# A change to a kernel

A Trainium2 kernel in raw Bass. Each change is traced through the code before it is run; then its result is given, and at the end why.

## The inputs

From the reference program:

~~~python
kernel_name = 'mk_gps_d1_gnn_r16_6ddc1e'
~~~

The reference program's inputs, by name, type and shape:

~~~text
x: float32 [6250, 256]
src: int32 [100000]
dst: int32 [100000]
L0_gnn_W1: float32 [256, 256]
L0_gnn_b1: float32 [256]
L0_gnn_W2: float32 [256, 256]
L0_gnn_att_src: float32 [256]
L0_gnn_att_dst: float32 [256]
L0_gnn_b2: float32 [256]
L0_mix_w_qkv: float32 [1536, 256]
L0_mix_w_out: float32 [256, 512]
L0_mix_b_out: float32 [256]
L0_ffn_Wg: float32 [256, 8]
L0_ffn_bg: float32 [8]
L0_ffn_W1: float32 [8, 256, 512]
L0_ffn_b1: float32 [8, 512]
L0_ffn_W2: float32 [8, 512, 256]
L0_ffn_b2: float32 [8, 256]
~~~

## The kernel

This version passes the check below. Parts that the changes do not touch are left out, as marked.

~~~python
import concourse.bass as bass
from concourse import mybir
from contextlib import ExitStack
F32 = mybir.dt.float32
BF16 = mybir.dt.bfloat16
I32 = mybir.dt.int32
ALU = mybir.AluOpType
ACT = mybir.ActivationFunctionType
AX = mybir.AxisListType
P = 128
N, D, E = 6250, 256, 100000
NB = 50
# ... lines 13 to 15 left out
TG = 7
TP = TG * P
NT = 784
GV = 8
NV = 832
NG = NV // GV
W = D + 2
HEADS, DH = 8, 64
INNER = HEADS * DH
NE, HID = 8, 512
# ... lines 26 to 32 left out
TB = 5
TT = TB * P
class Steps:
    def __init__(self, eng, sem, pace):
        self.eng, self.sem, self.pace, self.n, self.base = eng, sem, pace, 0, 0
    def add(self, ins):
        ins.then_inc(self.sem, 1)
        self.n += 1
    def last(self, plain=False):
        if self.n or not isinstance(self.base, int):
            hold(self.eng, self.sem, self.base + self.n, self.pace, plain)
    def loop(self, done, per):
        self.outer = (self.base, self.n, per)
        self.base, self.n = self.base + self.n + done * per, 0
    def end(self, bodies):
        base, n, per = self.outer
        assert self.n == per, (self.n, per)
        self.base, self.n = base, n + bodies * per
def hold(eng, sem, value, pace, plain=False):
    eng.wait_ge(sem, value)
    if not isinstance(value, int) and not plain:
        eng.sem_inc(pace, 1)
def layernorm(v, st, src, pitch, X, stats, sm, mean, rstd, act_root, root_done, apply=True):
# ... lines 56 to 81 left out
    with v.Fori(0, NB // TB) as i:
        for k in range(TB):
            ins = v.tensor_scalar(X[:, bass.ds(i * (TB * XP) + k * XP, D)],
                                  src[:, bass.ds(i * (TB * pitch) + k * pitch, D)], mean[:, bass.ds(i * TB + k, 1)], rstd[:, bass.ds(i * TB + k, 1)],
                                  ALU.subtract, ALU.mult)
        st.loop(i, 1)
        st.add(ins)
    st.end(NB // TB)
# ... lines 90 to 92 left out
def program(nc, x, src, dst, gW1, gb1, gW2, att_s, att_d, gb2, w_qkv, w_out, b_out, Wg, bg, fW1, fb1, fW2, fb2, out):
    ctx = ExitStack()
    def dram(name, shape, dt=F32):
        return nc.dram_tensor(name, shape, dt, kind="Internal").ap()
# ... lines 97 to 104 stand in the diff
    wm_rows = dram("wm_rows", (TP, 2 * P))
    ad_edge = dram("ad_edge", (TP * P + NP, 1))
    XS = dram("XS", (NTL * P, W))
    YS = dram("YS", ((2 * NP + NTL * P), D))
    with ctx:
# ... lines 110 to 117 left out
            def sem(name):
                sems.append(nc.alloc_semaphore(name=name))
                return sems[-1]
            return sem
        sb, pb, sem = mk(ctx)
        X = sb("X", [P, NB * XP])
        ACC = sb("ACC", [P, NB * W])
        ident = sb("ident", [P, P])
        iota_f = sb("iota_f", [P, P])
# ... lines 127 to 131 left out
        pace = {n: sem("pace_" + n) for n in ("act", "pe", "dve", "pool", "sp")}
        Xb = X[:, :].rearrange("p (b d) -> p b d", d=XP)
        Ab = ACC[:, :].rearrange("p (b d) -> p b d", d=W)
        edges = ctx.enter_context(ExitStack())
        sb, pb, sem = mk(edges)
        idx = sb("idx", [P, TP], I32)
        rel = sb("rel", [P, TP])
        blkv = sb("blkv", [1, TP], I32)
        tvI = sb("tvI", [P, TG], I32)
        blkS = sb("blkS", [P, TP], BF16)
        start = sb("start", [P, NB], I32)
        io_b = sb("io_b", [P, NB], BF16)
        with ExitStack() as sc:
            sb, pb, _ = mk(sc)
# ... lines 146 to 150 left out
            sT = sb("sT", [P, TG, P], I32)
            dT = sb("dT", [P, TG, P], I32)
            dF = sb("dF", [P, TG, P])
            sF = sb("sF", [P, TG, P])
            sE = sb("sE", [P, TP], I32)
# ... lines 156 to 167 stand in the diff
            tv = sb("tv", [P, TG])
# ... lines 169 to 197 stand in the diff
            e_in = sem("a_e_in")
            written = sem("a_written")
            tiles_out = sem("a_tiles_out")
            rows_in = sem("a_rows_in")
            ends_ready = sem("a_ends_ready")
            tv_ready = sem("a_tv_ready")
            bv_out = sem("a_bv_out")
            gathered = sem("a_gathered")
# ... lines 206 to 213 stand in the diff
            steps = sem("a_steps")
            low_ready = sem("a_low_ready")
            block = sc.enter_context(nc.Block())
            parts = NB // TB // 2
            def table_rows(eng, scale, i, first, sems):
                for k in range(TB):
                    ins = scale(ACC[:, bass.ds(i * (TB * W) + (first + k) * W, D)],
                                X[:, bass.ds(i * (TB * XP) + (first + k) * XP, D)],
                                dinv[:, bass.ds(i * TB + first + k, 1)])
                ins.then_inc(sems, 1)
            @block.gpsimd
            def _(g):
                g.memset(ident[:, :], 0.0).then_inc(consts, 1)
                g.iota(iota_f[:, :], [[1, P]], base=0, channel_multiplier=0,
# ... lines 228 to 250 stand in the diff
                for a, to in ((src, sT), (dst, dT)):
                    whole = (TG - 1) * P * P
                    left = (E - whole) // P
                    sp.dma_start(to[:, 0:TG - 1, :], a[0:whole].rearrange("(g t p) -> t g p", p=P, t=P)).then_inc(e_in, 16)
# ... lines 255 to 269 stand in the diff
                sp.dma_start(low_s.rearrange("(g t p) -> t g p", t=P, p=P), lowsB[:, :, :]).then_inc(written, 16)
                sp.wait_ge(a_blank, 1)
                sp.dma_start(ad_edge.rearrange("(p f) o -> p (f o)", p=P), blank[:, :]).then_inc(written, 16)
                sp.wait_ge(tv_ready, 2)
                sp.dma_start(blk_row.rearrange("(g t) -> t g", t=P), bvI[:, :], allow_slow_non_contiguous=True).then_inc(bv_out, 16)
                sp.wait_ge(bv_out, 80)
                sp.dma_start(blkv[:, :], blk_row.unsqueeze(0)).then_inc(bv_out, 16)
                for k in range(parts):
                    for j in range(2):
                        sp.wait_ge(y_ready[j], k + 1)
                        b = (j * parts + k) * TB
                        sp.dma_start(node_rows(table1)[:, b:b + TB, :], Ab[:, b:b + TB, 0:D]).then_inc(written, 16)
# ... lines 282 to 284 left out
            def _(a):
                body = slice(0, FULL * P)
# ... lines 287 to 293 left out
                with a.Fori(0, NB // TB) as i:
                    for k in range(TB):
                        rows_x = X[:, bass.ds(i * (TB * XP) + k * XP, D)]
                        ins = a.activation(rows_x, rows_x, ACT.Identity, bias=shift[:, bass.ds(i * TB + k, 1)],
                                           scale=rstd[:, bass.ds(i * TB + k, 1)])
                    ins.then_inc(normed, 1)
                a.wait_ge(root_in, 2)
                a.activation(sm[:, 1, :], sm[:, 0, :], ACT.Sqrt).then_inc(root_out, 1)
                a.wait_ge(normed, NB // TB)
                a.wait_ge(dinv_ready, 1)
                with a.Fori(0, parts) as i:
# ... lines 305 to 334 stand in the diff
                v.memset(Xb[:, FULL:NB, :], 0.0).then_inc(padded, 1)
# ... lines 336 to 348 stand in the diff
                st.last()
                v.tensor_copy(endF[:, 0:2, :], endI[:, :, :]).then_inc(ends_ready, 1)
                st.add(v.tensor_scalar(lowI[:, :, :], sT[:, :, :], P - 1, None, ALU.bitwise_and))
                st.last()
# ... lines 353 to 371 stand in the diff
                st.last()
                v.wait_ge(x_in, 32)
                layernorm(v, st, X, XP, X, stats, sm, mean[:, :], rstd[:, :], root_in, root_out, apply=False)
# ... lines 375 to 381 stand in the diff
                st.last()
                st.add(v.memset(dq[:, :], 0.0))
                st.last()
                st.add(v.tensor_tensor_scan(vs[:, :], tmp[:, :], dq[:, :], 0.0, ALU.add, ALU.add))
                st.last()
                st.add(v.tensor_tensor(vs[:, :], vs[:, :], tmp[:, :], ALU.subtract))
                st.last()
                st.add(v.tensor_tensor(tmp[:, :], rows[:, 0, :], vs[:, :], ALU.subtract))
                st.last()
                st.add(v.tensor_copy(dq[:, 0:1], tmp[:, 0:1]))
                st.add(v.tensor_tensor(dq[:, 1:TP], tmp[:, 1:TP], tmp[:, 0:TP - 1], ALU.subtract))
                st.last()
                for k in range(TG):
                    s = viota[:, k:k + 1]
                    st.add(v.tensor_scalar(tmp[:, :], vs[:, :], s, None, ALU.is_le, ALU.add,
                                           accum_out=tv[:, k:k + 1]))
                    st.add(v.scalar_tensor_tensor(rows[:, 0, :], vs[:, :], s, dq[:, :], ALU.is_le, ALU.mult,
                                                  accum_out=bv[:, k:k + 1]))
# ... lines 400 to 403 left out
                v.tensor_copy(tvI[:, :], tv[:, :]).then_inc(tv_ready, 1)
                st.add(v.tensor_scalar(tmp[:, 0:TG], bv[:, :], float(NB - 1), None, ALU.min))
                st.last()
# ... lines 407 to 455 stand in the diff
                st.last()
                st.last()
                v.sem_inc(dinv_ready, 1)
                v.wait_ge(normed, NB // TB)
                with v.Fori(0, parts) as i:
                    table_rows(v, lambda to, rows_x, d: v.tensor_scalar(to, rows_x, d, None, ALU.mult), i,
                               parts * TB, y_ready[1])
                st.last()
        def skewed(eng, stages, n=NB):
            lag = len(stages) - 1
            first = lag + lag % 2 + 2
            for step in range(first):
                for j, f in enumerate(stages):
                    if step >= j:
                        f(step - j, (step - j) % 2)
            with eng.Fori(first // 2, n // 2) as i:
                for h in range(2):
                    for j, f in enumerate(stages):
# ... lines 474 to 483 left out
        class Slots:
            def __init__(self, sc, tag, slots, table):
                sb, pb, sem = mk(sc)
# ... lines 487 to 504 left out
        def aggregate(slots, weighted, side=None):
# ... lines 506 to 509 left out
            def rounds(eng, body, name):
                before, make, after = side[name] if side else (None, lambda eng: [], None)
# ... lines 512 to 537 left out
            with ExitStack() as sc:
                sb, pb, sem = mk(sc)
# ... lines 540 to 552 left out
                def _(a):
                    a.wait_ge(extra, 1)
                    def fill(s, at):
                        if weighted:
                            a.copy(G[:, s, :, D + 1], ME[:, at])
                        a.copy(ring[:, s, :], idx[:, at]).then_inc(idx_ready, 1)
# ... lines 559 to 599 left out
                def _(v):
                    v.memset(G[:, :, :, D:W], 1.0).then_inc(extra, 1)
                    v.sem_inc(added, banks)
                    def onehots(s, at):
                        for k in range(GV):
                            if weighted:
                                ins = v.tensor_scalar(S[:, s % 2, k, :], iota_f[:, :], rel[:, at(k)], WE[:, at(k)],
                                                      ALU.is_equal, ALU.mult)
                            else:
                                ins = v.tensor_scalar(S[:, s % 2, k, :], iota_f[:, :], rel[:, at(k)], None,
                                                      ALU.is_equal)
                        ins.then_inc(onehot, 1)
                    onehots(0, lambda k: slice(k, k + 1))
                    regs = [v.alloc_register(name=f"{tag}block{k}") for k in range(GV)]
                    def body(g, step):
                        for s in range(SLOTS):
                            onehots(s + 1, lambda k: bass.ds(g * (SLOTS * GV) + (s + 1) * GV + k, 1))
                            v.load(regs, blkv[0:1, bass.ds(g * (SLOTS * GV) + s * GV, GV)])
                            for k in range(GV):
# ... lines 619 to 622 left out
                                v.tensor_tensor(o, o, ps[k % banks][:, 0:W], ALU.add).then_inc(added, 1)
# ... lines 624 to 626 left out
        def linear_attention(sc):
            sb, pb, sem = mk(sc)
# ... lines 629 to 657 left out
            turned = sem("m_turned")
# ... lines 659 to 687 left out
            def pe(t):
                def turn(n, par):
# ... lines 690 to 694 left out
                    ins.then_inc(turned, 1)
# ... lines 696 to 746 left out
            def dve_before(v):
                st = Steps(v, steps, pace["dve"])
                for n, (_, _, _, to, c, f) in enumerate(turns):
                    v.wait_ge(wt, n + 1)
                    v.tensor_copy(to[:, c, f * P:(f + 1) * P], pk[:, (n % 2) * 512:(n % 2) * 512 + P]).then_inc(wc, 1)
# ... lines 752 to 799 left out
        sb, pb, sem = mk(edges)
# ... lines 801 to 803 left out
        with ExitStack() as sc:
            sb, pb, sem = mk(sc)
# ... lines 806 to 809 left out
            junk = sb("junk", [P, D])
# ... lines 811 to 820 left out
            turned = sem("c_turned")
# ... lines 822 to 831 left out
            def _(sp):
                sp.dma_start(W1[:, :, :], gW1.rearrange("(k p) n -> p k n", p=P)).then_inc(w_in, 16)
                sp.dma_start(W2[:, :, 0:D], gW2.rearrange("(k p) n -> p k n", p=P)).then_inc(w_in, 16)
                sp.dma_start(att[:, 0, :], att_s.partition_broadcast(P)).then_inc(w_in, 16)
                sp.dma_start(att[:, 1, :], att_d.partition_broadcast(P)).then_inc(w_in, 16)
# ... lines 837 to 841 left out
                sp.dma_start(node_rows(table2), Ab[:, :, 0:D]).then_inc(saved, 16)
# ... lines 843 to 845 left out
            def _(g):
                g.memset(blank[:, :], 0.0).then_inc(blanked, 1)
                g.wait_ge(blanked, 1)
                g.memset(blank[:, D:D + 1], float(1 << 20)).then_inc(blanked, 1)
            @block.vector
            def _(v):
                v.wait_ge(w_in, 80)
                for j in range(2):
                    for k in range(2):
                        if j + k:
                            v.wait_ge(w_ready, 2 * j + k)
                        v.scalar_tensor_tensor(junk[:, :], W2[:, k, 0:D], 1.0, att[:, j, :], ALU.mult, ALU.mult,
                                               accum_out=W2[:, k, D + j:D + j + 1]).then_inc(w_ready, 1)
# ... lines 859 to 884 left out
            def _(t):
                t.wait_ge(w_ready, 4)
                def turn(n, par):
# ... lines 888 to 891 left out
                    ins.then_inc(turned, 1)
# ... lines 893 to 900 left out
                def xw(n, par):
                    hold(t, h_ready, n + 1, pace["pe"])
                    reuse(t, xw_out, n, pace["pe"])
                    for k in range(2):
                        ins = t.matmul(px[par][:, 0:W], HT[:, par, k, :], W2[:, k, :], start=(k == 0), stop=(k == 1))
                    ins.then_inc(xw_done, 1)
                skewed(t, [rest_step, turn, hidden, xw])
        with ExitStack() as sc:
            sb, pb, sem = mk(sc)
            def spare(k, n=1, dt=F32):
                return ACC[:, k * TP:(k + n) * TP]
            parts = sb("d_parts", [P, 3, NB], BF16)
            rest = sb("d_rest", [P, NB])
            LR = sb("d_LR", [P, 2, GV * P], BF16)
# ... lines 915 to 921 stand in the diff
            R = spare(11)[:, 0:2 * GV * NB].rearrange("p (h k b) -> p h k b", h=2, k=GV)
            row = ACC[0:1, 12 * TP:12 * TP + 5 * P].rearrange("p (k q) -> p k q", q=P)
            rw = ACC[0:1, 13 * TP - 2 * P:13 * TP + 8 * P].rearrange("p (k q) -> p k q", q=P)
            ZM = spare(9, 2).rearrange("p (j e) -> p j e", j=2)
            WV = spare(0, 2).rearrange("p (g e) -> p g e", e=2 * P)
            Z, M = ZM[:, 0, :], ZM[:, 1, :]
            pr = [pb(f"d_pr{i}", [P, 512]) for i in range(2)]
            pt = [pb(f"d_pt{i}", [P, 512]) for i in range(2)]
            pe = pb("d_pe", [P, 512])
            consts = sem("d_consts")
# ... lines 932 to 937 left out
            turned = sem("d_turned")
            copied = [sem("d_copied_act"), sem("d_copied_dve")]
            d_in = sem("d_d_in")
# ... lines 941 to 949 left out
            cleared = sem("d_cleared")
            steps = sem("d_steps")
            block = sc.enter_context(nc.Block())
# ... lines 953 to 959 stand in the diff
                    sp.dma_start(LR[:, h, :], low_s[bass.ds(i * (2 * GV * P) + h * (GV * P), GV * P)
                                                    ].partition_broadcast(P)).then_inc(low_in[h], 16)
                load(0, 0)
                load(0, 1)
                with sp.Fori(1, half // 2) as i:
# ... lines 965 to 974 left out
            def _(g):
                g.iota(pidx[:, :], [[0, 1]], base=0, channel_multiplier=1,
                       allow_small_or_imprecise_dtypes=True).then_inc(consts, 1)
# ... lines 978 to 986 left out
                g.memset(ACC[:, 2 * TP:9 * TP], 0.0).then_inc(cleared, 1)
                g.memset(ACC[:, 11 * TP:], 0.0).then_inc(cleared, 1)
                g.wait_ge(cleared, 2)
            @block.scalar
            def _(a):
                later.first_indices(a)
                for n in range(0, TG, 2):
                    a.wait_ge(turned, n + 1)
                    a.copy(Z[:, n * P:(n + 1) * P], pt[0][:, 0:P]).then_inc(copied[0], 1)
                a.wait_ge(e_ready, 2)
                a.activation(Z, Z, ACT.Exp).then_inc(w_ready, 1)
                for n in range(0, 2 * TG, 2):
                    a.wait_ge(turned, TG + n + 1)
                    a.copy(WE[:, (n // 2) * P:(n // 2 + 1) * P], pt[0][:, 0:P]).then_inc(copied[0], 1)
            @block.tensor
            def _(t):
# ... lines 1003 to 1022 left out
                for n in range(TG):
                    if n >= 2:
                        t.wait_ge(copied[n % 2], n // 2)
                    t.transpose(pt[n % 2][:, 0:P], vals[:, n::TG], ident[:, :]).then_inc(turned, 1)
                t.wait_ge(ends_ready, 2)
                for k in range(3):
                    ins = t.transpose(pe[0:1, k * P:(k + 1) * P], ends[:, 2 + k:3 + k], ident[:, :])
                ins.then_inc(ends_turned, 1)
                t.wait_ge(carry_ready, 1)
                for k in range(3):
                    ins = t.transpose(pe[:, 384 + k:385 + k], rw[:, k, :], ident[0:1, 0:1])
                ins.then_inc(ends_turned, 1)
                t.wait_ge(gathered, 16 * TG)
                t.wait_ge(copied[0], (TG + 1) // 2)
                t.wait_ge(copied[1], TG // 2)
                for n in range(2 * TG):
                    if n >= 2:
                        t.wait_ge(copied[n % 2], ((TG + 1) // 2, TG // 2)[n % 2] + n // 2)
                    t.transpose(pt[n % 2][:, 0:P], WV[:, n // 2, (n % 2) * P:(n % 2 + 1) * P],
                                ident[:, :]).then_inc(turned, 1)
            @block.vector
            def _(v):
# ... lines 1045 to 1051 stand in the diff
                st.last()
                st.add(v.tensor_copy(ends[:, 0:1], dF[:, 0:1]))
                st.add(v.tensor_copy(ends[:, 1:2], dF[:, TP - 1:TP]))
                st.add(v.tensor_tensor(rest[:, :], AS[:, :], parts[:, 0, :], ALU.subtract))
                st.add(v.tensor_tensor(same[:, 1:TP], dF[:, 1:TP], dF[:, 0:TP - 1], ALU.is_equal))
# ... lines 1057 to 1061 left out
                st.add(v.tensor_tensor(rest[:, :], rest[:, :], parts[:, 1, :], ALU.subtract))
# ... lines 1063 to 1066 left out
                v.wait_ge(consts, 1)
                def spread(i, h):
# ... lines 1069 to 1072 left out
                    v.tensor_tensor(OB[:, h, :, :],
                                    blkS[:, bass.ds(i * (2 * GV) + h * GV, GV)].unsqueeze(2).to_broadcast([P, GV, NB]),
                                    io_b[:, :].unsqueeze(1).to_broadcast([P, GV, NB]),
                                    ALU.is_equal).then_inc(lt_ready, 1)
                def pick(i, h):
                    hold(v, r_done, i * 2 + h + 1, pace["dve"])
                    hold(v, lt_ready, i * 2 + h + 1, pace["dve"])
                    v.tensor_tensor(R[:, h, :, :], pr[h][:, 0:GV * NB].rearrange("p (k b) -> p k b", b=NB),
                                    OB[:, h, :, :], ALU.mult).then_inc(picked, 1)
# ... lines 1082 to 1093 left out
                first, last = row[:, 0, :], row[:, 1, :]
# ... lines 1095 to 1116 left out
                for n in range(1, TG, 2):
                    v.wait_ge(turned, n + 1)
                    v.tensor_copy(Z[:, n * P:(n + 1) * P], pt[1][:, 0:P]).then_inc(copied[1], 1)
                v.wait_ge(copied[0], (TG + 1) // 2)
                v.wait_ge(copied[1], TG // 2)
# ... lines 1122 to 1163 left out
                v.tensor_tensor(Z, Z, M, ALU.subtract).then_inc(e_ready, 1)
                v.wait_ge(wm_out, 32)
                v.memset(ACC[:, 9 * TP:11 * TP], 0.0)
                for n in range(1, 2 * TG, 2):
                    v.wait_ge(turned, TG + n + 1)
                    v.tensor_copy(ME[:, (n // 2) * P:(n // 2 + 1) * P], pt[1][:, 0:P]).then_inc(copied[1], 1)
                v.wait_ge(turned, 3 * TG)
# ... lines 1171 to 1173 left out
        sb, pb, sem = mk(ctx)
        wgt = sb("wgt", [P, 2, NB])
        mean, rstd = dinv, AS
        with ExitStack() as sc:
            sb, pb, sem = mk(sc)
# ... lines 1179 to 1194 left out
            rows_in = [sem("f_rows_in0"), sem("f_rows_in1")]
            taken = sem("f_taken")
            turned = sem("f_turned")
# ... lines 1198 to 1208 left out
            def _(sp):
                sp.dma_start(brow[:, 0, :], gb2.partition_broadcast(P)).then_inc(w_in, 16)
                sp.dma_start(brow[:, 1, :], b_out.partition_broadcast(P)).then_inc(w_in, 16)
                def load(n, par):
                    if not isinstance(n, int) or n >= 2:
                        hold(sp, summed, n - 1, pace["sp"])
                    for rows, to in ((table2, XW), (x_pad, XR)):
                        sp.dma_start(to[:, par, :, :], rows[bass.ds(n * (2 * P), 2 * P), :].rearrange(
                            "(b l) c -> l b c", l=P)).then_inc(rows_in[par], 16)
# ... lines 1218 to 1246 left out
            def _(t):
                def turn(n, par):
# ... lines 1249 to 1254 left out
                    ins.then_inc(turned, 1)
                def mix(n, par):
                    hold(t, xt_ready, n + 1, pace["pe"])
                    reuse(t, summed, n, pace["pe"])
                    for b in range(2):
                        to = pm[par][:, b * D:(b + 1) * D]
# ... lines 1261 to 1324 left out
        sb, pb, sem = mk(g_all)
# ... lines 1326 to 1329 left out
        with ExitStack() as sc:
            sb, pb, sem = mk(sc)
# ... lines 1332 to 1340 left out
            tri = sb("g_tri", [P, NE, NE])
# ... lines 1342 to 1356 left out
            consts = sem("g_consts")
            taken = sem("g_taken")
            turned = sem("g_turned")
# ... lines 1360 to 1369 left out
            def _(sp):
                sp.dma_start(GW[:, :, :], Wg.rearrange("(k p) e -> p k e", p=P)).then_inc(w_in, 16)
                sp.dma_start(GB[:, :], bg.unsqueeze(0)).then_inc(w_in, 16)
# ... lines 1373 to 1379 left out
            def _(g):
                g.memset(tri[:, :, :], 1.0).then_inc(consts, 1)
                g.memset(ones[:, :], 1.0).then_inc(consts, 1)
                g.memset(upper[:, :], 1.0).then_inc(consts, 1)
                g.iota(token[:, :], [[P, NB]], base=0, channel_multiplier=1,
                       allow_small_or_imprecise_dtypes=True).then_inc(consts, 1)
                g.wait_ge(consts, 4)
                g.affine_select(out=tri[:, :, :], in_=tri[:, :, :], compare_op=ALU.is_gt, fill=0.0,
                                base=0, pattern=[[-1, NE], [1, NE]], channel_multiplier=0).then_inc(consts, 1)
                g.affine_select(out=upper[:, :], in_=upper[:, :], compare_op=ALU.is_gt, fill=0.0,
                                base=0, pattern=[[1, P]], channel_multiplier=-1).then_inc(consts, 1)
# ... lines 1391 to 1410 left out
            def _(t):
                t.wait_ge(w_in, 32)
                t.wait_ge(consts, 6)
                def turn(n, par):
# ... lines 1415 to 1420 left out
                    ins.then_inc(turned, 1)
                def gate(n, par):
                    hold(t, xt_ready, n + 1, pace["pe"])
                    reuse(t, sc_ready, n, pace["pe"])
                    for b in range(2):
                        to = pg[par][:, b * NE:(b + 1) * NE]
# ... lines 1427 to 1436 left out
            def _(v):
# ... lines 1438 to 1451 left out
                v.wait_ge(consts, 6)
# ... lines 1453 to 1522 left out
        with ExitStack() as sc:
            sb, pb, sem = mk(sc)
# ... lines 1525 to 1534 left out
            to = sb("h_to", [P, 2], I32)
# ... lines 1536 to 1541 left out
            consts = sem("h_consts")
            rows_in = [sem("h_rows_in0"), sem("h_rows_in1")]
            turned = sem("h_turned")
# ... lines 1545 to 1560 left out
            def _(sp):
                sp.dma_start(B1[:, :], fb1.rearrange("e h -> (e h)").partition_broadcast(P)).then_inc(b_in, 16)
                sp.dma_start(B2[:, :], fb2.rearrange("e h -> (e h)").partition_broadcast(P)).then_inc(b_in, 16)
                def load(n, par):
                    reuse(sp, turned, n, pace["sp"])
                    reuse(sp, to_ready, n, pace["sp"])
                    sp.dma_start(XR[:, par, :], XS[bass.ds(n * P, P), :]).then_inc(rows_in[par], 16)
                skewed(sp, [load], NTL)
            @block.gpsimd
            def _(g):
                g.iota(place[:, :], [[0, 1]], base=0, channel_multiplier=1,
                       allow_small_or_imprecise_dtypes=True).then_inc(consts, 1)
# ... lines 1573 to 1591 left out
            def _(t):
                reg1 = t.alloc_register(name="expert_up")
                reg2 = t.alloc_register(name="expert_down")
                def turn(n, par):
# ... lines 1596 to 1599 left out
                    ins.then_inc(turned, 1)
# ... lines 1601 to 1626 left out
            def _(v):
                reg1 = v.alloc_register(name="expert_b1")
                reg2 = v.alloc_register(name="expert_b2")
                v.wait_ge(consts, 1)
                v.wait_ge(b_in, 32)
                def target(n, par):
                    hold(v, rows_in[par], n * 8 + (16 if par == 0 else 8), pace["dve"])
                    if isinstance(n, int):
                        v.memset(own[:, 3:4], float(n * P)).then_inc(ids, 1)
                    else:
                        v.tensor_scalar(own[:, 3:4], own[:, 3:4], float(P), None, ALU.add).then_inc(ids, 1)
# ... lines 1638 to 1640 left out
                    v.tensor_tensor(own[:, 1:2], own[:, 0:1], XR[:, par, D + 1:D + 2], ALU.not_equal).then_inc(ids, 1)
# ... lines 1642 to 1665 left out
                def bias_y(n, par):
# ... lines 1667 to 1672 left out
                    v.tensor_copy(to[:, par:par + 1], later[:, 2, par:par + 1]).then_inc(kept3, 1)
# ... lines 1674 to 1676 left out
        with ExitStack() as sc:
            sb, pb, sem = mk(sc)
# ... lines 1679 to 1695 left out
            def _(a):
# ... lines 1697 to 1705 left out
                a.dma_start(out[last * P:FULL * P, :].rearrange("(b l) d -> l b d", l=P),
                            Ab[:, last:FULL, 0:D]).then_inc(stored, 16)
                a.dma_start(out[FULL * P:N, :], Ab[0:REST, FULL, 0:D]).then_inc(stored, 16)
# ... lines 1709 to 1711 left out
                def add(n, par):
                    acc = ACC[:, bass.ds(n * (TB * W), TB * W)].rearrange("p (b c) -> p b c", c=W)[:, :, 0:D]
                    hold(v, y_in[par], n * 16 + (32 if par == 0 else 16), pace["dve"])
                    v.tensor_tensor(acc, acc, YB[:, par, 0, :].rearrange("p (b d) -> p b d", d=D), ALU.add
                                    ).then_inc(half, 1)
                    hold(v, half, n + 1, pace["dve"])
                    v.tensor_tensor(acc, acc, YB[:, par, 1, :].rearrange("p (b d) -> p b d", d=D), ALU.add
                                    ).then_inc(added, 1)
# ... lines 1720 to 1737 left out
~~~

## The check

Each version is built for the chip and then run in the instruction-level simulator with its race detector on. The run must end, and the outputs must be finite and agree with the reference within bounds. A version can fail by a data race, a semaphore race, a deadlock, NaN or inf, wrong values, a read of memory that it has not written, or a refusal by the build. The simulator fills memory that was never written with NaN and refuses most reads of bytes that still belong to an earlier tile.

## Change 1, to the kernel above

~~~diff
--- before.py
+++ after.py
@@ -97,8 +97,8 @@
     x_pad = dram("x_pad", (NP, D))
     table1 = dram("table1", (NP, D))
     table2 = dram("table2", (NP, D))
-    src_rows = dram("src_rows", (TP, P), I32)
-    dst_rows = dram("dst_rows", (TP, P), I32)
+    src_rows = dram("src_rows", (TP, P))
+    dst_rows = dram("dst_rows", (TP, P))
     ends = dram("ends", (4, TP))
     blk_row = dram("blk_row", (TP,), I32)
     low_s = dram("low_s", (TP * P,), BF16)
@@ -156,12 +156,12 @@
             lowI = sb("lowI", [P, TG, P], I32)
             lowsB = sb("lowsB", [P, TG, P], BF16)
             blank = sb("blank", [P, TP + NB])
-            tri = sb("tri", [P, 2, P])
+            shifts = sb("shifts", [P, 2, P])
             deg = sb("deg", [P, NB])
             pre = sb("pre", [P, 4, NB])
             endI = sb("endI", [P, 2, TG], I32)
             endF = sb("endF", [P, 4, TG])
-            rows = sb("rows", [P, 2, TP])
+            rows = sb("rows", [P, 3, TP])
             vs = sb("vs", [P, TP])
             dq = sb("dq", [P, TP])
             tmp = sb("tmp", [P, TP])
@@ -169,29 +169,27 @@
             bv = sb("bv", [P, TG])
             bvI = sb("bvI", [P, TG], I32)
             viota = sb("viota", [P, TG])
-            srcV = sb("srcV", [P, TG, P], I32)
-            dstV = sb("dstV", [P, TG, P], I32)
             srcVf = sb("srcVf", [P, TG, P])
             dstVf = sb("dstVf", [P, TG, P])
-            dE = sb("dE", [P, TP], I32)
-            blkD = sb("blkD", [P, TP], BF16)
-            lowE = sb("lowE", [P, TP], BF16)
-            blkEi = sb("blkEi", [P, TP], I32)
-            io_l = sb("io_l", [P, P], BF16)
-            OL = sb("OL", [P, 2, GV, P], BF16)
-            OB = sb("OB", [P, 2, GV, NB], BF16)
-            zero = sb("zero", [P, P], BF16)
+            node = sb("node", [P, NB])
+            tiles = sb("tiles", [P, NB])
+            tilesI = sb("tilesI", [P, NB], I32)
+            before = sb("before", [P, NB])
+            first = sb("first", [P, NB + 1])
+            junk = ACC[:, NB * P:NB * P + TB * TP].rearrange("p (k e) -> p k e", e=TP)
+            ahead = ACC[:, 0:NB * P].rearrange("p (b e) -> p b e", e=P)
             tp = [pb(f"tpA{i}", [P, 512]) for i in range(2)]
-            hist = pb("hist", [P, 512])
-            psum = pb("pre_psum", [P, 512])
-            deg_ready = sem("a_deg_ready")
+            nxt = pb("a_nxt", [P, 512])
+            tiles_ready = sem("a_tiles_ready")
+            ahead_in = sem("a_ahead_in")
+            first_ready = sem("a_first_ready")
             shift = sb("shift", [P, NB])
             pad_out = sem("a_pad_out")
             norm_ready = sem("a_norm_ready")
             normed = sem("a_normed")
             dinv_ready = sem("a_dinv_ready")
             a_blank = sem("a_blank")
-            prefixed = sem("a_prefixed")
+            next_done = sem("a_next_done")
             consts = sem("a_consts")
             padded = sem("a_padded")
             x_in = sem("a_x_in")
@@ -206,8 +204,6 @@
             vf_ready = sem("a_vf_ready")
             turned = sem("a_turned")
             copied = sem("a_copied")
-            oh_ready = sem("a_oh_ready")
-            oh_used = sem("a_oh_used")
             root_in = sem("a_root_in")
             root_out = sem("a_root_out")
             y_ready = [sem("a_y_ready_act"), sem("a_y_ready_dve")]
@@ -228,23 +224,32 @@
                        allow_small_or_imprecise_dtypes=True).then_inc(consts, 1)
                 g.iota(viota[:, :], [[P, TG]], base=0, channel_multiplier=1,
                        allow_small_or_imprecise_dtypes=True).then_inc(consts, 1)
-                g.memset(zero[:, :], 0.0).then_inc(consts, 1)
-                g.memset(tri[:, :, :], 1.0).then_inc(consts, 1)
+                g.memset(shifts[:, :, :], 0.0).then_inc(consts, 1)
+                g.iota(node[:, :], [[P, NB]], base=0, channel_multiplier=1,
+                       allow_small_or_imprecise_dtypes=True).then_inc(consts, 1)
                 g.iota(pre[:, 3, :], [[P, NB]], base=TP * P, channel_multiplier=1,
                        allow_small_or_imprecise_dtypes=True).then_inc(consts, 1)
                 g.memset(blank[:, :], 0.0).then_inc(a_blank, 1)
                 g.wait_ge(consts, 6)
-                g.affine_select(out=tri[:, 0, :], in_=tri[:, 0, :], compare_op=ALU.is_gt, fill=0.0,
-                                base=0, pattern=[[1, P]], channel_multiplier=-1).then_inc(consts, 1)
+                g.affine_select(out=shifts[:, 0, :], in_=shifts[:, 0, :], compare_op=ALU.not_equal, fill=1.0,
+                                base=-1, pattern=[[-1, P]], channel_multiplier=1).then_inc(consts, 1)
+                g.affine_select(out=shifts[:, 1, :], in_=shifts[:, 1, :], compare_op=ALU.not_equal, fill=1.0,
+                                base=P - 1, pattern=[[-1, P]], channel_multiplier=P).then_inc(consts, 1)
                 g.affine_select(out=ident[:, :], in_=ident[:, :], compare_op=ALU.not_equal, fill=1.0,
                                 base=0, pattern=[[-1, P]], channel_multiplier=1).then_inc(consts, 1)
                 g.wait_ge(tiles_out, 32)
                 g.wait_ge(tv_ready, 1)
                 for k in range(TG):
-                    for rows_d, to in ((src_rows, srcV), (dst_rows, dstV)):
+                    for rows_d, to in ((src_rows, srcVf), (dst_rows, dstVf)):
                         g.indirect_dma_start(to[:, k, :], None, rows_d[:, :],
                                              bass.IndirectOffsetOnAxis(ap=tvI[:, k:k + 1], axis=0)
                                              ).then_inc(gathered, 16)
+                for b in range(NB):
+                    if b % 10 == 0:
+                        g.wait_ge(tiles_ready, b // 10 + 1)
+                    g.indirect_dma_start(ahead[:, b, :], None, dst_rows[:, :],
+                                         bass.IndirectOffsetOnAxis(ap=tilesI[:, b:b + 1], axis=0)
+                                         ).then_inc(ahead_in, 16)
             @block.sync
             def _(sp):
                 sp.wait_ge(padded, 4)
@@ -255,15 +260,15 @@
                     sp.dma_start(to[0:left, TG - 1, :], a[whole:whole + left * P].rearrange("(t p) -> t p", p=P)).then_inc(e_in, 16)
                     sp.dma_start(to[left:left + 1, TG - 1, 0:E - whole - left * P],
                                  a[whole + left * P:E].unsqueeze(0)).then_inc(e_in, 16)
-                sp.wait_ge(e_in, 96)
-                sp.dma_start(src_rows.rearrange("(g t) p -> t g p", t=P), sT[:, :, :]).then_inc(tiles_out, 16)
-                sp.dma_start(dst_rows.rearrange("(g t) p -> t g p", t=P), dT[:, :, :]).then_inc(tiles_out, 16)
                 sp.wait_ge(ends_ready, 1)
                 for k in range(4):
                     sp.dma_start(ends[k, :].rearrange("(g t) -> t g", t=P), endF[:, k, :], allow_slow_non_contiguous=True).then_inc(bv_out, 16)
                 sp.wait_ge(bv_out, 64)
-                for k in range(2):
-                    sp.dma_start(rows[:, k, :], ends[k, :].partition_broadcast(P)).then_inc(rows_in, 16)
+                for k, row in enumerate((0, 1, 3)):
+                    sp.dma_start(rows[:, k, :], ends[row, :].partition_broadcast(P)).then_inc(rows_in, 16)
+                sp.wait_ge(vf_ready, 2)
+                sp.dma_start(src_rows.rearrange("(g t) p -> t g p", t=P), sF[:, :, :]).then_inc(tiles_out, 16)
+                sp.dma_start(dst_rows.rearrange("(g t) p -> t g p", t=P), dF[:, :, :]).then_inc(tiles_out, 16)
                 sp.wait_ge(x_in, 32)
                 sp.dma_start(node_rows(x_pad), Xb[:, :, 0:D]).then_inc(pad_out, 16)
                 sp.wait_ge(low_ready, 1)
@@ -305,30 +310,20 @@
                     table_rows(a, lambda to, rows_x, d: a.activation(to, rows_x, ACT.Copy, scale=d), i, 0, y_ready[0])
             @block.tensor
             def _(t):
-                t.wait_ge(consts, 8)
-                t.wait_ge(vf_ready, 1)
-                for n in range(2 * TG):
+                t.wait_ge(consts, 9)
+                t.wait_ge(vf_ready, 2)
+                for n in range(TG):
                     if n >= 2:
                         t.wait_ge(copied, n - 1)
-                    part = dF if n < TG else sF
-                    t.transpose(tp[n % 2][:, 0:P], part[:, n % TG, :], ident[:, :]).then_inc(turned, 1)
-                t.matmul(hist[:, 0:NB], zero[:, :], zero[:, 0:NB], start=True, stop=False)
-                with t.Fori(0, NT // GV // 2) as i:
-                    for h in range(2):
-                        t.wait_ge(oh_ready, i * 2 + h + 1)
-                        for k in range(GV):
-                            mm = t.matmul(hist[:, 0:NB], OL[:, h, k, :], OB[:, h, k, :], start=False, stop=False)
-                        mm.then_inc(oh_used, 1)
-                t.matmul(hist[:, 0:NB], zero[:, :], zero[:, 0:NB], start=False, stop=True
-                         ).then_inc(oh_used, 1)
+                    t.transpose(tp[n % 2][:, 0:P], sF[:, n, :], ident[:, :]).then_inc(turned, 1)
                 t.wait_ge(vf_ready, 3)
                 for n in range(2 * TG):
                     part = dstVf if n < TG else srcVf
-                    t.wait_ge(copied, 2 * TG + n - 1)
+                    t.wait_ge(copied, TG + n - 1)
                     t.transpose(tp[n % 2][:, 0:P], part[:, n % TG, :], ident[:, :]).then_inc(turned, 1)
-                t.wait_ge(deg_ready, 1)
-                t.matmul(psum[:, 0:NB], tri[:, 0, :], deg[:, :], start=True, stop=True)
-                t.matmul(psum[:, 64:64 + NB], tri[:, 1, :], deg[:, :], start=True, stop=True).then_inc(prefixed, 1)
+                t.wait_ge(first_ready, 1)
+                t.matmul(nxt[:, 0:NB], shifts[:, 0, :], first[:, 0:NB], start=True, stop=False)
+                t.matmul(nxt[:, 0:NB], shifts[:, 1, :], first[:, 1:NB + 1], start=False, stop=True).then_inc(next_done, 1)
             @block.vector
             def _(v):
                 st = Steps(v, steps, pace["dve"])
@@ -336,13 +331,11 @@
                 v.memset(sT[:, TG - 1, :], 0).then_inc(padded, 1)
                 v.memset(dT[:, TG - 1, :], NP - 1).then_inc(padded, 1)
                 v.memset(eps_t[:, :], EPS).then_inc(padded, 1)
-                st.add(v.memset(Ab[:, :, D:W], 0.0))
                 v.wait_ge(e_in, 96)
                 st.add(v.tensor_copy(dF[:, :, :], dT[:, :, :]))
                 st.last()
                 st.add(v.tensor_copy(endF[:, 2, :], dF[:, :, 0]))
-                st.add(v.tensor_copy(sF[:, :, :], sT[:, :, :]))
-                st.last()
+                v.tensor_copy(sF[:, :, :], sT[:, :, :]).then_inc(vf_ready, 1)
                 v.tensor_copy(endF[:, 3, :], dF[:, :, P - 1]).then_inc(vf_ready, 1)
                 st.add(v.tensor_scalar(endI[:, 0, :], dT[:, :, 0], 7, None, ALU.arith_shift_right))
                 st.add(v.tensor_scalar(endI[:, 1, :], dT[:, :, P - 1], 7, None, ALU.arith_shift_right))
@@ -353,19 +346,12 @@
                 st.add(v.tensor_copy(lowsB[:, :, :], lowI[:, :, :]))
                 st.last()
                 v.sem_inc(low_ready, 1)
-                for n in range(2 * TG):
+                for n in range(TG):
                     v.wait_ge(turned, n + 1)
-                    to = (dE if n < TG else sE)[:, (n % TG) * P:(n % TG + 1) * P]
-                    v.tensor_copy(to, tp[n % 2][:, 0:P]).then_inc(copied, 1)
-                v.wait_ge(copied, 2 * TG)
-                v.wait_ge(consts, 8)
-                st.add(v.tensor_scalar(blkEi[:, :], dE[:, :], 7, None, ALU.arith_shift_right))
-                st.add(v.tensor_scalar(dE[:, :], dE[:, :], P - 1, None, ALU.bitwise_and))
-                st.add(v.tensor_copy(io_l[:, :], iota_f[:, :]))
+                    v.tensor_copy(sE[:, n * P:(n + 1) * P], tp[n % 2][:, 0:P]).then_inc(copied, 1)
+                v.wait_ge(copied, TG)
+                v.wait_ge(consts, 9)
                 st.add(v.tensor_copy(io_b[:, :], iota_f[:, 0:NB]))
-                st.last()
-                st.add(v.tensor_copy(lowE[:, :], dE[:, :]))
-                st.add(v.tensor_copy(blkD[:, :], blkEi[:, :]))
                 st.add(v.tensor_scalar(sE[:, :], sE[:, :], 7, None, ALU.arith_shift_right))
                 st.last()
                 st.add(v.tensor_copy(blkS[:, :], sE[:, :]))
@@ -375,7 +361,7 @@
                 st.add(v.scalar_tensor_tensor(shift[:, :], mean[:, :], -1.0, rstd[:, :], ALU.mult, ALU.mult))
                 st.last()
                 v.sem_inc(norm_ready, 1)
-                v.wait_ge(rows_in, 32)
+                v.wait_ge(rows_in, 48)
                 st.add(v.tensor_tensor(tmp[:, :], rows[:, 1, :], rows[:, 0, :], ALU.subtract))
                 st.last()
                 st.add(v.tensor_scalar(tmp[:, :], tmp[:, :], 1.0, None, ALU.add))
@@ -407,49 +393,54 @@
                 v.tensor_copy(bvI[:, :], tmp[:, 0:TG]).then_inc(tv_ready, 1)
                 st.add(v.tensor_scalar(bv[:, :], bv[:, :], float(P), None, ALU.mult))
                 st.last()
-                def onehots(h, at):
-                    v.tensor_tensor(OL[:, h, :, :], lowE[:, at].unsqueeze(2).to_broadcast([P, GV, P]),
-                                    io_l[:, :].unsqueeze(1).to_broadcast([P, GV, P]), ALU.is_equal)
-                    v.tensor_tensor(OB[:, h, :, :], blkD[:, at].unsqueeze(2).to_broadcast([P, GV, NB]),
-                                    io_b[:, :].unsqueeze(1).to_broadcast([P, GV, NB]),
-                                    ALU.is_equal).then_inc(oh_ready, 1)
-                for h in range(2):
-                    onehots(h, slice(h * GV, (h + 1) * GV))
-                with v.Fori(1, NT // GV // 2) as i:
-                    for h in range(2):
-                        hold(v, oh_used, i * 2 + h - 1, pace["dve"])
-                        onehots(h, bass.ds(i * (2 * GV) + h * GV, GV))
+                for b in range(0, NB, 10):
+                    with v.Fori(b // 5, b // 5 + 2) as i:
+                        st.loop(i - b // 5, 1)
+                        st.last()
+                        for k in range(5):
+                            ins = v.tensor_scalar(junk[:, k, :], rows[:, 2, :], node[:, bass.ds(i * 5 + k, 1)], None, ALU.is_lt,
+                                                  ALU.add, accum_out=tiles[:, bass.ds(i * 5 + k, 1)])
+                        st.add(ins)
+                    st.end(2)
+                    st.last()
+                    v.tensor_copy(tilesI[:, b:b + 10], tiles[:, b:b + 10]).then_inc(tiles_ready, 1)
                 v.wait_ge(gathered, 32 * TG)
-                st.add(v.tensor_copy(dstVf[:, :, :], dstV[:, :, :]))
-                v.tensor_copy(srcVf[:, :, :], srcV[:, :, :]).then_inc(vf_ready, 1)
-                st.last()
+                v.wait_ge(vf_ready, 2)
                 for k in range(TG):
                     ins = v.tensor_scalar(dstVf[:, k, :], dstVf[:, k, :], bv[:, k:k + 1], None, ALU.subtract)
                 ins.then_inc(vf_ready, 1)
                 for n in range(2 * TG):
-                    v.wait_ge(turned, 2 * TG + n + 1)
+                    v.wait_ge(turned, TG + n + 1)
                     to = (rel if n < TG else idx)[:, (n % TG) * P:(n % TG + 1) * P]
                     v.tensor_copy(to, tp[n % 2][:, 0:P]).then_inc(copied, 1)
-                v.wait_ge(oh_used, NT // GV + 1)
-                v.tensor_copy(deg[:, :], hist[:, 0:NB]).then_inc(deg_ready, 1)
-                v.wait_ge(deg_ready, 1)
+                v.wait_ge(ahead_in, 16 * NB)
+                st.last()
+                with v.Fori(0, NB // TB) as i:
+                    st.loop(i, 1)
+                    st.last()
+                    for k in range(TB):
+                        ins = v.tensor_scalar(junk[:, k, 0:P], ACC[:, bass.ds(i * (TB * P) + k * P, P)],
+                                              node[:, bass.ds(i * TB + k, 1)], None, ALU.is_lt, ALU.add,
+                                              accum_out=before[:, bass.ds(i * TB + k, 1)])
+                    st.add(ins)
+                st.end(NB // TB)
+                st.add(v.memset(first[:, NB:NB + 1], 0.0))
+                st.last()
+                st.add(v.memset(Ab[:, :, D:W], 0.0))
+                v.scalar_tensor_tensor(first[:, 0:NB], tiles[:, :], float(P), before[:, :], ALU.mult, ALU.add
+                                       ).then_inc(first_ready, 1)
+                v.wait_ge(next_done, 1)
+                v.wait_ge(first_ready, 1)
+                st.add(v.tensor_tensor(deg[:, :], nxt[:, 0:NB], first[:, 0:NB], ALU.subtract))
+                st.last()
+                st.add(v.tensor_scalar(deg[:, :], deg[:, :], 0.0, None, ALU.max))
+                st.last()
                 st.add(v.tensor_scalar(pre[:, 2, :], deg[:, :], 0.5, None, ALU.is_lt))
-                st.add(v.memset(pre[:, 0, :], 0.0))
-                st.last()
-                v.wait_ge(prefixed, 1)
-                st.add(v.tensor_copy(pre[:, 1, :], psum[:, 64:64 + NB]))
-                st.last()
-                st.add(v.tensor_tensor_scan(pre[:, 0, :], pre[:, 1, :], pre[:, 0, :], 0.0, ALU.add, ALU.add))
-                st.last()
-                st.add(v.tensor_tensor(pre[:, 0, :], pre[:, 0, :], pre[:, 1, :], ALU.subtract))
-                st.last()
-                st.add(v.tensor_tensor(pre[:, 0, :], pre[:, 0, :], psum[:, 0:NB], ALU.add))
-                st.last()
-                st.add(v.tensor_tensor(pre[:, 1, :], pre[:, 3, :], pre[:, 0, :], ALU.subtract))
+                st.add(v.tensor_tensor(pre[:, 1, :], pre[:, 3, :], first[:, 0:NB], ALU.subtract))
                 st.last()
                 st.add(v.tensor_tensor(pre[:, 1, :], pre[:, 1, :], pre[:, 2, :], ALU.mult))
                 st.last()
-                st.add(v.tensor_tensor(start[:, :], pre[:, 0, :], pre[:, 1, :], ALU.add))
+                st.add(v.tensor_tensor(start[:, :], first[:, 0:NB], pre[:, 1, :], ALU.add))
                 v.tensor_scalar(sm[:, 0, :], deg[:, :], 1.0, None, ALU.add).then_inc(root_in, 1)
                 v.wait_ge(root_out, 2)
                 st.add(v.reciprocal(dinv[:, :], sm[:, 1, :]))
@@ -915,7 +906,6 @@
             LT = sb("d_LT", [P, 2, GV * P], BF16)
             OB = sb("d_OB", [P, 2, GV, NB], BF16)
             pidx = sb("d_pidx", [P, 1])
-            dI = sb("d_dI", [P, TP], I32)
             ends = sb("d_ends", [P, 5])
             cr = sb("d_cr", [P, 3])
             vals, same, SF, SB, first_run, last_run, FW, BW, ADe = (spare(k) for k in range(9))
@@ -953,7 +943,7 @@
             half = NT // GV
             @block.sync
             def _(sp):
-                sp.dma_start(dI[:, :], dst_rows.rearrange("(p g) t -> p (g t)", g=TG)).then_inc(d_in, 16)
+                sp.dma_start(FW, dst_rows.rearrange("(p g) t -> p (g t)", g=TG)).then_inc(d_in, 16)
                 def load(i, h):
                     if not isinstance(i, int):
                         hold(sp, lt_ready, i * 2 + h - 1, pace["sp"])
@@ -1045,7 +1035,6 @@
                 st = Steps(v, steps, pace["dve"])
                 v.wait_ge(d_in, 16)
                 dF = FW
-                st.add(v.tensor_copy(dF, dI[:, :]))
                 st.add(v.tensor_copy(parts[:, 0, :], AS[:, :]))
                 st.add(v.memset(same, 0.0))
                 st.add(v.memset(vals, 0.0))
~~~

### Trace

1. The diff, in order.
 - `src_rows` and `dst_rows` become F32.
 - `tri` becomes `shifts`; `rows` grows to [P, 3, TP].
 - The int copies, one-hot tiles, `zero`, `hist` and `psum` go. `node`, `tiles`, `tilesI`, `before`, `first` and bank `nxt` arrive, with `junk` and `ahead` as views of `ACC`.
 - Semaphores: `tiles_ready`, `ahead_in`, `first_ready` and `next_done` are new; `deg_ready`, `prefixed`, `oh_*` go.
 - Pool: `consts` reaches 9, gathers land in `srcVf`/`dstVf`, and 50 gathers fill `ahead`.
 - SP: row stores now come from `sF`/`dF` after `vf_ready` 2, and a third `rows` broadcast is added.
 - PE: 7 first transposes rather than 14, no histogram, and two shift matmuls.
 - DVE: counts by comparison replace the histogram, and the memset of `Ab[:, :, D:W]` moves late.
 - Phase d: `dI` is gone and the DMA writes `FW`.

2. Constants. Six Pool instructions that raise `consts` precede `g.wait_ge(consts, 6)`: ident, iota_f, viota, shifts, node, pre[3]. Three selects follow, giving 9, which PE and DVE await. For `shifts[:, 0]` the expression is -1 + p - j, so ones sit at p = j+1. For `shifts[:, 1]`, 127 + 128p - j is zero only at p = 0, j = 127. With the matmul computing lhsT.T @ rhs, output row j < 127 is `first[j+1, b]`, and row 127 is `first[0, b+1]`. Together they give the successor of node b*128+p.

3. Does `vf_ready` still count properly? The copy to `sF` makes 1, the copy to `endF[:, 3]` makes 2, and the last `dstVf` subtraction makes 3. All come from DVE. `dF` was awaited by `st.last()` before either copy, so at 2 both `sF` and `dF` are complete for PE and SP. The removed `st.last()` only separated copies with disjoint outputs. SP's read of `endF` waits on `ends_ready`, which follows a step wait for instructions issued after the `endF[:, 2]` and `endF[:, 3]` copies; the Trainium skill's PSUM page describes the VectorE queue as strict FIFO.

4. Row data: `bv_out` is 64 after four end stores, three broadcasts raise `rows_in` to 48, and DVE waits 48. Row 3 of `ends` is the last destination of every tile and lands in `rows[:, 2, :]`. The later `scalar_tensor_tensor` overwrites only `rows[:, 0, :]`. The blk_row store still makes 80.

5. Tile bank reuse, with an odd count now. First phase n = 0..6 uses banks 0,1,0,1,0,1,0. Second phase n = 0 uses bank 0 again and waits for `copied` TG + 0 - 1 = 6, yet the bank's last copy is the seventh. Is the bank overwritten too soon? PE first waits `vf_ready` 3, which DVE raises only after its own `v.wait_ge(copied, TG)`, thus after 7. For n = 1, bank 1 was last used at first-phase n = 5, copy 6, and the wait is 7. For n = 2 the wait is 8, the copy of second-phase n = 0; at n = 13 it is 19, the copy of n = 11. DVE waits `turned` TG + n + 1, from 8 to 21. The short wait is covered.

6. The first DVE loop. For b = 0, i takes 0 and 1; for b = 20, 4 and 5; for b = 40, 8 and 9. `st.loop(i - b // 5, 1)` makes the base n + 0, then n + 1, and `st.last()` waits for the prior trip before `junk` is rewritten. One `st.add` per trip matches per = 1, and `st.end(2)` adds 2. Columns i*5+k cover b..b+9. The following `st.last()` precedes the copy to `tilesI`, so `tiles_ready` b//10 + 1 on Pool is the right group. The `accum_out` form matches the `tv` one, fp32 in SBUF.

7. Gathers. `dst_rows` is complete by `tiles_out` 32 and offsets by `tiles_ready`. Index bound: E = 100000 fills 781 tiles and 32 entries; the rest hold 6399. For node ≤ 6399, at most 781 tiles have a last element below it, under TP = 896. `ahead` takes ACC columns 0..6399 and `junk` 6400..10879 of 12900, so the in-flight DMAs and the DVE scratch writes are disjoint. DVE waits `ahead_in` 16*50 = 800, the full total, so shared in-flight increments do not matter.

8. Values. `first = tiles*128 + before` is the count of sorted edges below the node. For node 6250 it is 781*128 + 32 = 100000, so node 6249's difference is its degree and the empty padded nodes give 0. Node 6399 gets successor 0 through `first[:, NB]`, clamped by max to 0; it is padding, so its lost pad count reaches no row below N. Sorting is already implied by the old prefix-sum starts. All numbers stay under 2^24 in fp32.

9. `first[:, NB]` is memset and awaited with `st.last()` before the producer of `first_ready`; PE therefore sees the whole tile written. The two matmuls use start True then False over the same 50 columns of one bank, and `next_done` sits on the last. DVE waits it, then reads `nxt` as its sole PSUM input.

10. ACC aliasing afterwards. The memset of `Ab[:, :, D:W]` follows an `st.last()` covering the final loop trip, so no count loses data. Its own step is awaited before `dinv_ready`, which gates ACT's table rows. DVE's rows follow in its own stream. Columns 0:D are fully rewritten by 10 groups of 5 blocks, so no stale gather values survive.

11. Phase d: can the DMA into `FW` (ACC columns 5376..6271) meet an earlier user, notably the table2 store? The wait for `saved` is in left-out lines. The printed old DVE code wrote `FW`, `same` and `vals` after `d_in` alone, so protection likely lies before this block. Inside, the printed Pool clear of 2*TP:9*TP comes after left-out waits; DVE reads `dF` only after `d_in` 16.

12. Liveness and build. SP's row stores need only early DVE work; Pool needs SP and `tv_ready`; the tile loops need no Pool gather; PE's shifts need `first_ready`. No cycle shows. SBUF and PSUM use shrink.

13. Forecast: a pass. The riskiest access is the second-phase transpose into `tp[0]` with a wait one short, closed by `t.wait_ge(vf_ready, 3)`. The remaining doubt is the `FW` DMA beside unseen phase-d lines.

Verdict before the run: it passes the check (chance of passing: 82 in 100).

### Result

The version passed the check.

## Why change 1 passed

A near version failed with a data race:

~~~text
RaceCondition: Single-core race (core 0)
WRITE(tmp) without proper synchronization with prior op WRITE(tmp) which is DVE instruction #111, but this WRITE is only synchronized with DVE instructions through #110.
Prior Instruction I-736 : DVE TensorScalarPtr out=[dt.float32@tmp_set:[[896, 128], [1, 896]], dt.float32@tiles_set:R[DVE_tmp_734][[50, 128], [1, 1]]] in=[dt.float32@rows_set+1792:[[2688, 128], [1, 896]], dt.float32@node_set:R[DVE_tmp_737][[50, 128], [1, 1]]] op0=AluOpType.is_lt reverse0=False op1=AluOpType.add reverse1=False apply_transpose=False is_tensor_scalar_addr=False is_scalar_tensor_tensor=False is_tensor_tensor_scan=False negate_second_output=False 
[cut]
~~~

From that version to this one:

~~~diff
--- before.py
+++ after.py
@@ -177,5 +177,5 @@
             before = sb("before", [P, NB])
             first = sb("first", [P, NB + 1])
-            junk = sb("junk_a", [P, P])
+            junk = ACC[:, NB * P:NB * P + TB * TP].rearrange("p (k e) -> p k e", e=TP)
             ahead = ACC[:, 0:NB * P].rearrange("p (b e) -> p b e", e=P)
             tp = [pb(f"tpA{i}", [P, 512]) for i in range(2)]
@@ -396,8 +396,9 @@
                 for b in range(0, NB, 10):
                     with v.Fori(b // 5, b // 5 + 2) as i:
+                        st.loop(i - b // 5, 1)
+                        st.last()
                         for k in range(5):
-                            ins = v.tensor_scalar(tmp[:, :], rows[:, 2, :], node[:, bass.ds(i * 5 + k, 1)], None, ALU.is_lt,
+                            ins = v.tensor_scalar(junk[:, k, :], rows[:, 2, :], node[:, bass.ds(i * 5 + k, 1)], None, ALU.is_lt,
                                                   ALU.add, accum_out=tiles[:, bass.ds(i * 5 + k, 1)])
-                        st.loop(i - b // 5, 1)
                         st.add(ins)
                     st.end(2)
@@ -416,9 +417,10 @@
                 st.last()
                 with v.Fori(0, NB // TB) as i:
+                    st.loop(i, 1)
+                    st.last()
                     for k in range(TB):
-                        ins = v.tensor_scalar(junk[:, :], ACC[:, bass.ds(i * (TB * P) + k * P, P)],
+                        ins = v.tensor_scalar(junk[:, k, 0:P], ACC[:, bass.ds(i * (TB * P) + k * P, P)],
                                               node[:, bass.ds(i * TB + k, 1)], None, ALU.is_lt, ALU.add,
                                               accum_out=before[:, bass.ds(i * TB + k, 1)])
-                    st.loop(i, 1)
                     st.add(ins)
                 st.end(NB // TB)
~~~

The easiest place to break was the discarded elementwise output of the counting instructions. Only `accum_out` is kept, but every `v.tensor_scalar` still writes a full tile.

Here `junk[:, k, :]` gives each of the five writes of a trip its own row, and `st.loop(i - b // 5, 1)` with `st.last()` at the top of the body waits for the last trip's step before any row is written again. Across groups, the `st.last()` after `st.end(2)` does the same.

The near version wrote all five results to `tmp[:, :]` and had no wait in the body. Its message names I-736, a write of `tmp` with its accumulator in `tiles`, as DVE instruction #111, while the next write is synchronized only through #110. The second write is not named; likely it is the next `k` of the same trip.

The deciding rule comes from the message: two DVE writes of the same bytes need a wait or an explicit drain between them, queue order notwithstanding. The Trainium skill's VectorE page states the like only for a read after a write.

The `before` loop was given the same rows and wait; its old single `junk` tile would likely have raced too (not run).

On a chip. No chip run of this version is shown, and a pass in the simulator leaves that open.

The trace in hindsight. The forecast was right. Step 6 decided it: it found that `st.last()` waits for the prior trip before `junk` is rewritten. It did not say that the five writes within a trip go to separate rows `k`, which is the other half of the protection; the view's bounds in step 7, columns 6400 to 10879 of 12900, recount correctly. 

Step 11 rested on left-out lines for the wait between the `table2` store and the DMA into `FW`. The pass settles that doubt for the simulator only. It likewise bears out step 5's `copied` wait of 6 for seven copies, closed by `vf_ready` 3.

To carry over. When a count is taken through `accum_out` and the elementwise output is thrown away, check that output as a real write: each instruction needs its own bytes, a wait or an explicit drain, both within a trip and from one trip to the next.
